# A change to a kernel

A Trainium2 kernel in raw Bass. Each change is traced through the code before it is run; then its result is given, and at the end why.

## The inputs

From the reference program:

~~~python
kernel_name = 'mk_sandwich_d1_jaxref_r4_343e3b'
_drawn_inputs = setup_inputs
def setup_inputs(seed: int=0):
    np.random.seed(seed)
    _w = jnp.asarray
    def _L0_attn_setup():
        import jax, jax.numpy as jnp
        import numpy as np
        H = 16
        G = 4
        THETA = 10000.0
        def _rope(x, cos, sin):
            x0 = x[..., ::2]
            x1 = x[..., 1::2]
            r0 = x0 * cos - x1 * sin
            r1 = x0 * sin + x1 * cos
            return jnp.stack([r0, r1], axis=-1).reshape(x.shape)
        key = jax.random.key(seed)
        ks = jax.random.split(key, 5)
        B, S, D = (2, 512, 256)
        return {'x': jax.random.normal(ks[0], (B, S, D), jnp.float32), 'Wq': jax.random.normal(ks[1], (D, D), jnp.float32) * 0.02, 'Wk': jax.random.normal(ks[2], (D, D // G), jnp.float32) * 0.02, 'Wv': jax.random.normal(ks[3], (D, D // G), jnp.float32) * 0.02, 'Wo': jax.random.normal(ks[4], (D, D), jnp.float32) * 0.02}
    _L0_attn_in = _L0_attn_setup()
    def _L0_ffn_setup():
        import jax, jax.numpy as jnp
        import numpy as np
        THRESH_FACTOR = 0.7
        def ternary_quantize(w):
            delta = THRESH_FACTOR * jnp.mean(jnp.abs(w))
            return jnp.where(w > delta, 1.0, jnp.where(w < -delta, -1.0, 0.0)).astype(w.dtype)
        key = jax.random.key(seed)
        k1, k2, k3 = jax.random.split(key, 3)
        B, S, D_IN, D_OUT = (8, 1024, 256, 256)
        inp = {'input': jax.random.normal(k1, (B, S, D_IN), dtype=jnp.float32), 'weight': jax.random.normal(k2, (D_OUT, D_IN), dtype=jnp.float32) * (1.0 / np.sqrt(D_IN)), 'alpha': jnp.ones((1,), dtype=jnp.float32), 'bias': jax.random.normal(k3, (D_OUT,), dtype=jnp.float32) * (1.0 / np.sqrt(D_IN))}
        return inp
    _L0_ffn_in = _L0_ffn_setup()
    _d = {'L0_attn_x': _L0_attn_in['x'], 'L0_attn_Wq': _L0_attn_in['Wq'], 'L0_attn_Wk': _L0_attn_in['Wk'], 'L0_attn_Wv': _L0_attn_in['Wv'], 'L0_attn_Wo': _L0_attn_in['Wo'], 'L0_ffn_weight': _L0_ffn_in['weight'], 'L0_ffn_alpha': _L0_ffn_in['alpha'], 'L0_ffn_bias': _L0_ffn_in['bias']}
    _x0 = _d['L0_attn_x']
    _d['L0_attn_x'] = jax.random.normal(jax.random.fold_in(jax.random.key(seed), 1), (8, 1024, 256), dtype=_x0.dtype)
    del _x0
    return _d
def setup_inputs(seed=0):
    import zlib
    import numpy as np
    out = dict(_drawn_inputs(seed))
    spreads = {}
    factors = {'L0_attn_Wq': 3.738, 'L0_attn_Wk': 3.697, 'L0_ffn_bias': 8.0}
    for name, (base, spread) in spreads.items():
        noise = np.random.default_rng([zlib.crc32(name.encode()), seed]).standard_normal(out[name].shape)
        drawn = base * np.exp(spread * noise) if base else spread * noise
        out[name] = jnp.asarray(drawn.astype(out[name].dtype))
    for name, factor in factors.items():
        out[name] = (out[name] * factor).astype(out[name].dtype)
    return out
~~~

## The kernel

This version passes the check below.

~~~python
import concourse.bass as bass
from concourse import mybir
from contextlib import ExitStack
F32 = mybir.dt.float32
BF16 = mybir.dt.bfloat16
ALU = mybir.AluOpType
ACT = mybir.ActivationFunctionType
AX = mybir.AxisListType
P = 128
B, S, D = 8, 1024, 256
H, HKV = 16, 4
G = H // HKV
HD = D // H
NPAIR = HD // 2
HALF = S // 2
KT = S // P
ST = HALF // P
DT = D // P
EPS = 1e-5
THETA = 10000.0
SCALE = float(D) ** -0.5
THRESH = 0.7
QPARTS = (0, 0, 1, 1, 0, 2)
KPARTS = (0, 1, 0, 1, 2, 0)
NBLK = len(QPARTS)
KROWS = NBLK * HD
MROWS = 2
RING = 3
PSLOTS = 4
LAG = 2
AHEAD = 2
STEPS = HKV * KT
LAST = B - 1
NGROUP = 2 * HKV
VCOLS = 32
PRO = {11: [("XT", 0, 0), ("XT", 1, 0)], 12: [("XT", 0, 1), ("XT", 1, 1)],
       13: [("K", 0)], 14: [("K", 1)], 15: [("V",)], 17: [("Q", 0, 0)], 18: [("Q", 0, 1)]}
PRO1 = {9: [("Q", 1, 0)], 10: [("Q", 1, 1)]}
EPI = {4: [("OT", 3)], 7: [("ONT", 0), ("ONT", 1)], 8: [("WO", 0)], 9: [("WO", 1)],
       22: [("HT", 0), ("HT", 1)], 23: [("FF", 0)], 24: [("FF", 1)]}
OWN = {12: [("OT", 0)], 20: [("OT", 1)], 28: [("OT", 2)]}
X_MOM, A_MOM, Y_MOM, F_MOM = (0, 1), (10, 1), (17, 2), (27, 2)
X_NORM, A_NORM, Y_NORM, BIAS, F_NORM = 8, 14, 19, 25, 29
K_ROT, Q_ROT, Q1_ROT = 16, 20, 11
K_SPLIT, Q_SPLIT, Q1_SPLIT = 18, 23, 20
K_STAGE = 23
ROT_OPS = (3, 6, 6)
ROT_ALL = sum(ROT_OPS)
SPLIT_OPS = (4, 6, 6)
SPLIT_ALL = sum(SPLIT_OPS)
class Half:
    def __init__(self, b, qc, scores=True, maxima=HKV, pro=None, pro1=None, epi=None, base=0, steps=STEPS,
                 load_x=None, flush=True, turn=True):
        self.b, self.qc = b, qc
        self.scores = scores
        self.maxima = maxima
        self.pro = pro
        self.pro1 = pro1
        self.epi = epi
        self.base = base
        self.steps = steps
        self.load_x = load_x
        self.flush = flush
        self.group0 = b * NGROUP + qc * HKV
        self.turn = turn
        self.place = {}
        n = 0
        for s in range(steps):
            if scores:
                for j in range(G):
                    self.place["ST", s, j] = n
                    n += 1
            for job in self.jobs(s):
                self.place[job] = n
                n += 1
        self.count = n
    def turns(self, s):
        if s % KT != 2:
            return False
        g = s // KT
        return self.turn if g == 0 else g <= self.maxima
    def jobs(self, s):
        out = [("MT", s // KT)] if self.turns(s) else []
        if self.pro is not None:
            out += PRO.get(s, [])
        if self.pro1 is not None:
            out += PRO1.get(s, [])
        if self.epi is not None:
            out += EPI.get(s, [])
        if self.scores:
            out += OWN.get(s, [])
        return out
    def done(self, *job):
        return self.base + self.place[job] + 1
def sandwich_kernel(nc, x, wq, wk, wv, wo, wf, alpha, bias, rope_q, rope_k, out):
    ctx = ExitStack()
    with ctx:
        def sb(name, shape, dt):
            return ctx.enter_context(nc.sbuf_tensor(name, shape, dt))
        def sem(name):
            return ctx.enter_context(nc.semaphore(name))
        q_rows = sb("q_rows", [KROWS + MROWS, 2, H, HALF], BF16)
        k_rows = sb("k_rows", [KROWS + MROWS, HKV, S], BF16)
        k_next = sb("k_next", [KROWS, HKV, S], BF16)
        q_parts = sb("q_parts", [P, 3, 2, 2, HALF], BF16)
        k_parts = sb("k_parts", [P, 3, HALF], BF16)
        probs = sb("probs", [P, PSLOTS, G, HALF], F32)
        v_next = sb("v_next", [P, KT, HKV * HD], F32)
        v_cols = sb("v_cols", [P, HKV, KT, VCOLS], F32)
        row_max = sb("row_max", [P, 2, G * ST], F32)
        max_parts = sb("max_parts", [P, 2, MROWS, G * ST], BF16)
        max_rows = sb("max_rows", [MROWS * G * ST, 2, P], BF16)
        x_in = sb("x_in", [P, KT, D], F32)
        xT = sb("xT", [P, DT, S], F32)
        rot_in = sb("rot_in", [P, 2, 2, HALF], F32)
        rot_mul = sb("rot_mul", [P, 4, HALF], F32)
        rot_out = sb("rot_out", [P, 2, HALF], F32)
        cs_q = sb("cs_q", [P, 2, S], F32)
        cs_k = sb("cs_k", [P, 2, HALF], F32)
        heads = sb("heads", [P, 2, HALF], F32)
        turned = sb("turned", [P, 2, ST, P], F32)
        inv_sum = sb("inv_sum", [P, 2, ST, G], F32)
        attn = sb("attn", [P, ST, D], F32)
        actT = sb("actT", [P, DT, HALF], F32)
        act = sb("act", [P, ST, D], F32)
        res = sb("res", [P, ST, D], F32)
        wq_in = sb("wq_in", [P, DT, D], F32)
        wk_in = sb("wk_in", [P, DT, HKV * HD], F32)
        wv_sb = sb("wv_sb", [P, DT, HKV * HD], F32)
        wq_sb = sb("wq_sb", [P, DT, 2, NPAIR, H], F32)
        wk_sb = sb("wk_sb", [P, DT, 2, NPAIR, HKV], F32)
        wo_sb = sb("wo_sb", [P, DT, D], F32)
        wf_in = sb("wf_in", [P, DT, D], F32)
        wf_tern = sb("wf_tern", [P, DT, D], F32)
        wf_neg = sb("wf_neg", [P, DT, D], F32)
        wfT = sb("wfT", [P, DT, D], F32)
        bias_sb = sb("bias_sb", [P, D], F32)
        alpha_sb = sb("alpha_sb", [P, 1], F32)
        abs_sum = sb("abs_sum", [P, 1], F32)
        delta = sb("delta", [P, 2], F32)
        ones = sb("ones", [P, P], F32)
        ident = sb("ident", [P, P], F32)
        ident_h = sb("ident_h", [P, P], BF16)
        m_half = sb("m_half", [P, KT], F32)
        def stats(name, n):
            return (sb(f"{name}_bn", [P, n, 6], F32), sb(f"{name}_mv", [P, n, 2], F32),
                    sb(f"{name}_nm", [P, n], F32), sb(f"{name}_ve", [P, n], F32),
                    sb(f"{name}_rs", [P, n], F32))
        st_x, st_a, st_y, st_f = stats("sx", KT), stats("sa", ST), stats("sy", ST), stats("sf", ST)
        ring = ctx.enter_context(nc.psum_tensor("ring", [P, RING, 512], F32))
        smax = ctx.enter_context(nc.psum_tensor("smax", [P, 2, 2, 512], F32))
        pv = ctx.enter_context(nc.psum_tensor("pv", [P, 512], F32))
        passed = sem("passed")
        proj_loaded = sem("proj_loaded")
        late_loaded = sem("late_loaded")
        consts = sem("consts")
        w_cols = sem("w_cols")
        w_prep = sem("w_prep")
        abs_done = sem("abs_done")
        x_loaded = sem("x_loaded")
        res_loaded = sem("res_loaded")
        ring_full = sem("ring_full")
        ring_read = sem("ring_read")
        max_full = sem("max_full")
        max_read = sem("max_read")
        max_split = sem("max_split")
        max_loaded = sem("max_loaded")
        pv_step = sem("pv_step")
        heads_read = sem("heads_read")
        v_ready = sem("v_ready")
        x_mom = sem("x_mom")
        a_mom = sem("a_mom")
        y_mom = sem("y_mom")
        f_mom = sem("f_mom")
        x_norm = sem("x_norm")
        a_norm = sem("a_norm")
        y_norm = sem("y_norm")
        f_norm = sem("f_norm")
        biased = sem("biased")
        rot_step = sem("rot_step")
        parts_step = sem("parts_step")
        q_loaded = [sem("q_loaded0"), sem("q_loaded1")]
        k_staged = sem("k_staged")
        k_loaded = [sem(f"k_loaded{g}") for g in range(HKV)]
        normed = sem("normed")
        stored = sem("stored")
        def schedule(half, eng, prepare=None):
            h = Half(0, 0, scores=False, maxima=0, pro=0, load_x=None, flush=False, turn=False)
            half(h)
            at = h.count
            if prepare:
                prepare(at)
            h = Half(0, 0, scores=False, maxima=AHEAD, base=at, steps=AHEAD * KT, load_x=1, pro1=0,
                     flush=False, turn=False)
            h.group0 = -AHEAD
            half(h)
            at += h.count
            h = Half(0, 0, pro=1, base=at, flush=False)
            half(h)
            at += h.count
            n1 = Half(0, 1, pro1=0, epi=(0, 0)).count
            n0 = Half(0, 0, pro=0, epi=(0, 0)).count
            with eng.Fori(0, B - 2) as b:
                base = b * (n1 + n0) + at
                half(Half(b, 1, pro1=b + 1, epi=(b, 0), base=base, load_x=b + 2))
                half(Half(b + 1, 0, pro=b + 2, epi=(b, 1), base=base + n1))
            at += (B - 2) * (n1 + n0)
            h = Half(B - 2, 1, pro1=LAST, epi=(B - 2, 0), base=at)
            half(h)
            at += h.count
            h = Half(LAST, 0, epi=(B - 2, 1), base=at)
            half(h)
            at += h.count
            h = Half(LAST, 1, epi=(LAST, 0), maxima=HKV - AHEAD, base=at)
            half(h)
            at += h.count
            h = Half(B, 0, scores=False, maxima=0, epi=(B - 1, 1), base=at, turn=False)
            half(h)
        def at_least(eng, s, value):
            if not isinstance(value, int) or value > 0:
                eng.wait_ge(s, value)
        block = ctx.enter_context(nc.Block())
        @block.sync
        def _(eng):
            eng.sem_inc(stored, RAISED)
            eng.dma_start(x_in[:, :, :], x[0, :, :].rearrange("(t p) d -> p t d", p=P)).then_inc(x_loaded, 16)
            for dst, src in ((wk_in, wk), (wq_in, wq), (wv_sb, wv)):
                eng.dma_start(dst[:, :, :], src.rearrange("(t p) n -> p t n", p=P)).then_inc(proj_loaded, 16)
            eng.dma_start(cs_k[:, :, :], rope_k).then_inc(proj_loaded, 16)
            eng.dma_start(cs_q[:, :, :], rope_q.rearrange("c p s -> p c s")).then_inc(proj_loaded, 16)
            for dst, src in ((wf_in, wf), (wo_sb, wo)):
                eng.dma_start(dst[:, :, :], src.rearrange("(t p) n -> p t n", p=P)).then_inc(late_loaded, 16)
            eng.dma_start(bias_sb[:, :], bias.partition_broadcast(P)).then_inc(late_loaded, 16)
            eng.dma_start(alpha_sb[:, :], alpha.partition_broadcast(P)).then_inc(late_loaded, 16)
            def load_q(b, qc):
                eng.wait_ge(parts_step, b * SPLIT_ALL + sum(SPLIT_OPS[:2 + qc]))
                for blk, part in enumerate(QPARTS):
                    for eo in range(2):
                        r = blk * HD + eo * NPAIR
                        eng.dma_start(q_rows[r:r + NPAIR, qc, :, :],
                                      q_parts[:, part, eo, qc, :]).then_inc(q_loaded[qc], 16)
            def stage_k(b):
                eng.wait_ge(parts_step, b * SPLIT_ALL + SPLIT_OPS[0])
                for g in range(HKV):
                    at_least(eng, k_loaded[g], b * 16)
                for blk, part in enumerate(KPARTS):
                    for a in range(2):
                        eng.dma_start(k_next[blk * HD:(blk + 1) * HD, :, a * HALF:(a + 1) * HALF],
                                      k_parts[a * P // 2:(a + 1) * P // 2, part, :]).then_inc(k_staged, 16)
            def take_k(b, g):
                eng.wait_ge(k_staged, (b + 1) * 16 * 2 * NBLK)
                eng.dma_start(k_rows[0:KROWS, g, :], k_next[:, g, :]).then_inc(k_loaded[g], 16)
            def load_res(b, qc):
                eng.wait_ge(stored, RAISED + (b * 2 + qc) * 16)
                eng.dma_start(res[:, :, :], x[bass.ds(b, 1), qc * HALF:(qc + 1) * HALF, :]
                              .rearrange("a (t p) d -> p (a t) d", p=P)).then_inc(res_loaded, 16)
            def half(h):
                if h.load_x is not None:
                    eng.wait_ge(ring_full, h.base)
                    eng.sem_inc(passed, 1)
                    eng.dma_start(x_in[:, :, :], x[bass.ds(h.load_x, 1), :, :]
                                  .rearrange("a (t p) d -> p (a t) d", p=P)).then_inc(x_loaded, 16)
                if h.epi is not None:
                    load_res(*h.epi)
                if h.scores or h.flush:
                    eng.wait_ge(ring_full, h.base)
                    eng.sem_inc(passed, 1)
                if h.scores and h.qc == 1 and h.b is not LAST:
                    load_q(h.b + 1, 0)
                if h.scores and h.qc == 0 and h.flush:
                    load_q(h.b, 1)
                    take_k(h.b, HKV - 1)
                if h.scores and h.qc == 0 and not h.flush:
                    load_q(0, 1)
                for s in range(h.steps):
                    if h.turns(s):
                        par = (h.qc * HKV + s // KT + 1) % 2 if h.scores else 0
                        eng.wait_ge(ring_read, h.done("MT", s // KT))
                        g, qc = ((h.qc * HKV + s // KT + 1) % HKV, (h.qc * HKV + s // KT + 1) // HKV % 2) \
                            if h.scores else (0, 0)
                        eng.dma_start(q_rows[KROWS:KROWS + MROWS, qc, g * G:(g + 1) * G, :],
                                      max_rows[:, par, :]).then_inc(max_loaded, 16)
                    if h.scores and h.qc == 1 and s % KT == 0 and s > 0 and h.b is not LAST:
                        eng.wait_ge(ring_full, h.done("ST", s - 1, G - 1))
                        take_k(h.b + 1, s // KT - 1)
                    if h.pro is not None and s == K_STAGE:
                        stage_k(h.pro)
                        if not h.scores:
                            for g in range(HKV):
                                take_k(0, g)
                    if h.epi is not None and s == STEPS - 1:
                        eb, eq = h.epi
                        eng.wait_ge(f_norm, RAISED + (eb * 2 + eq + 1) * (ST + 2))
                        eng.dma_start(out[bass.ds(eb, 1), eq * HALF:(eq + 1) * HALF, :]
                                      .rearrange("a (t p) d -> p (a t) d", p=P), res[:, :, :])\
                           .then_inc(stored, 16)
                if h.pro is not None and not h.scores:
                    load_q(0, 0)
            schedule(half, eng)
            eng.wait_ge(stored, RAISED + 2 * B * 16)
        @block.gpsimd
        def _(eng):
            for s in (x_norm, a_norm, y_norm, f_norm):
                eng.sem_inc(s, RAISED)
            eng.memset(ident[:, :], 0.0).then_inc(consts, 1)
            eng.memset(ident_h[:, :], 0.0).then_inc(consts, 1)
            eng.wait_ge(consts, 2)
            for m in (ident, ident_h):
                eng.affine_select(out=m[:, :], in_=m[:, :], compare_op=ALU.not_equal, fill=1.0, base=0,
                                  pattern=[[-1, P]], channel_multiplier=1).then_inc(consts, 1)
            eng.memset(ones[:, :], 1.0).then_inc(consts, 1)
            eng.memset(m_half[:, :], -0.5).then_inc(consts, 1)
            eng.wait_ge(consts, 6)
            eng.memset(k_rows[KROWS:KROWS + MROWS, :, :], -1.0).then_inc(consts, 1)
            eng.wait_ge(consts, 7)
            eng.memset(v_cols[:, :, :, :], 0.0).then_inc(consts, 1)
            eng.wait_ge(consts, 8)
            eng.memset(v_cols[:, :, :, HD:HD + 1], 1.0).then_inc(consts, 1)
            eng.wait_ge(consts, CONSTS)
            def normalise(dst, src, st, n, mom, norm, nth, per):
                _, _, nm, ve, rs = st
                eng.wait_ge(mom, (nth + 1) * (2 * n + 2))
                eng.tensor_tensor(rs[:, :], ve[:, :], m_half[:, 0:n], ALU.pow).then_inc(norm, 1)
                eng.wait_ge(norm, RAISED + nth * per + 1)
                eng.sem_inc(passed, 1)
                for t in range(n):
                    eng.tensor_scalar(dst[:, t, :], src[:, t, :], nm[:, t:t + 1], rs[:, t:t + 1],
                                      ALU.add, ALU.mult).then_inc(norm, 1)
            def rotate_k(h):
                own, other = rot_in[:, 0, 0, :], rot_in[:, 0, 1, :]
                eng.wait_ge(ring_read, h.done("K", 1))
                at_least(eng, rot_step, h.pro * ROT_ALL)
                eng.tensor_tensor(rot_mul[:, 0, :], own, cs_k[:, 0, :], ALU.mult).then_inc(rot_step, 1)
                eng.tensor_tensor(rot_mul[:, 1, :], other, cs_k[:, 1, :], ALU.mult).then_inc(rot_step, 1)
                eng.wait_ge(rot_step, h.pro * ROT_ALL + 2)
                at_least(eng, parts_step, h.pro * SPLIT_ALL)
                eng.tensor_tensor(rot_out[:, 0, :], rot_mul[:, 0, :], rot_mul[:, 1, :],
                                  ALU.add).then_inc(rot_step, 1)
            def rotate_q(h, row, a):
                cs = cs_q[:, :, a * HALF:(a + 1) * HALF]
                even, odd = rot_in[:, 1, 0, :], rot_in[:, 1, 1, :]
                before = row * ROT_ALL + sum(ROT_OPS[:a + 1])
                eng.wait_ge(ring_read, h.done("Q", a, 1))
                eng.wait_ge(rot_step, before)
                eng.tensor_tensor(rot_mul[:, 0, :], even, cs[:, 0, :], ALU.mult).then_inc(rot_step, 1)
                eng.tensor_tensor(rot_mul[:, 1, :], odd, cs[:, 1, :], ALU.mult).then_inc(rot_step, 1)
                eng.tensor_tensor(rot_mul[:, 2, :], even, cs[:, 1, :], ALU.mult).then_inc(rot_step, 1)
                eng.tensor_tensor(rot_mul[:, 3, :], odd, cs[:, 0, :], ALU.mult).then_inc(rot_step, 1)
                eng.wait_ge(rot_step, before + 4)
                eng.wait_ge(parts_step, row * SPLIT_ALL + sum(SPLIT_OPS[:a + 1]))
                eng.tensor_tensor(rot_out[:, 0, :], rot_mul[:, 0, :], rot_mul[:, 1, :],
                                  ALU.subtract).then_inc(rot_step, 1)
                eng.tensor_tensor(rot_out[:, 1, :], rot_mul[:, 2, :], rot_mul[:, 3, :],
                                  ALU.add).then_inc(rot_step, 1)
            def take_v(h, b, g):
                eng.sem_inc(passed, 1)
                eng.tensor_copy(v_cols[:, g, :, 0:HD], v_next[:, :, g * HD:(g + 1) * HD])\
                   .then_inc(v_ready, 1)
            def half(h):
                if h.epi is not None:
                    nth = h.epi[0] * 2 + h.epi[1]
                for s in range(h.steps):
                    if h.scores and h.flush and h.qc == 0 and s == 3:
                        eng.wait_ge(pv_step, h.group0 * KT)
                        take_v(h, h.b, HKV - 1)
                    if h.scores and h.qc == 1 and s % KT == 3 and s > KT and h.b is not LAST:
                        g = s // KT - 1
                        eng.wait_ge(pv_step, (h.group0 + g + 1) * KT)
                        take_v(h, h.b + 1, g)
                    if h.pro is not None and s == X_NORM:
                        normalise(x_in, x_in, st_x, KT, x_mom, x_norm, h.pro, KT + 1)
                    if h.pro is not None and s == K_ROT:
                        rotate_k(h)
                        if not h.scores:
                            eng.wait_ge(ring_read, h.done("V"))
                            for g in range(HKV):
                                take_v(h, 0, g)
                    if h.pro is not None and s == Q_ROT:
                        rotate_q(h, h.pro, 0)
                    if h.pro1 is not None and s == Q1_ROT:
                        rotate_q(h, h.pro1, 1)
                    if h.epi is not None and s == A_NORM:
                        normalise(act, act, st_a, ST, a_mom, a_norm, nth, ST + 2)
                        eng.wait_ge(a_norm, RAISED + nth * (ST + 2) + ST + 1)
                        eng.wait_ge(res_loaded, (nth + 1) * 16)
                        eng.tensor_tensor(res[:, :, :], res[:, :, :], act[:, :, :], ALU.add).then_inc(a_norm, 1)
                    if h.epi is not None and s == Y_NORM:
                        normalise(act, res, st_y, ST, y_mom, y_norm, nth, ST + 1)
                    if h.epi is not None and s == BIAS:
                        eng.wait_ge(ring_read, h.done("FF", 1))
                        for t in range(ST):
                            eng.tensor_tensor(act[:, t, :], act[:, t, :], bias_sb[:, :], ALU.add)\
                               .then_inc(biased, 1)
                    if h.epi is not None and s == F_NORM:
                        normalise(act, act, st_f, ST, f_mom, f_norm, nth, ST + 2)
                        eng.wait_ge(f_norm, RAISED + nth * (ST + 2) + ST + 1)
                        eng.tensor_tensor(res[:, :, :], res[:, :, :], act[:, :, :], ALU.add).then_inc(f_norm, 1)
            eng.wait_ge(proj_loaded, 5 * 16)
            eng.wait_ge(late_loaded, 4 * 16)
            schedule(half, eng)
        @block.scalar
        def _(eng):
            def prepare(at):
                eng.wait_ge(late_loaded, 4 * 16)
                eng.activation(wf_neg[:, :, :], wf_in[:, :, :], ACT.Abs, accum_out=abs_sum[:, :])\
                   .then_inc(abs_done, 1)
                eng.wait_ge(w_prep, WP_TURNED)
                eng.activation(wfT[:, 0, :], ring[:, 0, 0:D], ACT.Copy).then_inc(abs_done, 1)
                eng.activation(wfT[:, 1, :], ring[:, 0, D:2 * D], ACT.Copy).then_inc(abs_done, 1)
            def move(dst, src):
                eng.activation(dst, src, ACT.Copy).then_inc(ring_read, 1)
            def half(h):
                n = 0
                for s in range(h.steps):
                    if s % KT == LAG and ((s > LAG and h.scores) or (s == LAG and h.flush)):
                        read_heads(h, s // KT - 1)
                    if h.scores:
                        step = h.group0 * KT + s
                        at_least(eng, pv_step, step - PSLOTS + 1)
                        for j in range(G):
                            eng.wait_ge(ring_full, h.done("ST", s, j))
                            eng.activation(probs[:, s % PSLOTS, j, :], ring[:, n % RING, :], ACT.Exp,
                                           scale=SCALE).then_inc(ring_read, 1)
                            n += 1
                    for job in h.jobs(s):
                        kind, a = job[0], job[1:]
                        src = ring[:, n % RING, :]
                        eng.wait_ge(ring_full, h.done(*job))
                        if kind == "MT":
                            par = (h.qc * HKV + a[0] + 1) % 2 if h.scores else 0
                            at_least(eng, max_loaded, (h.group0 + a[0]) * 16)
                            move(max_rows[:, par, :], src[0:MROWS * G * ST, 0:P // 2].bitcast(BF16))
                        elif kind == "XT":
                            move(xT[:, a[0], a[1] * HALF:(a[1] + 1) * HALF], src)
                        elif kind == "K":
                            at_least(eng, rot_step, (h.pro - 1) * ROT_ALL + 2)
                            move(rot_in[:, 0, a[0], :], src)
                        elif kind == "Q":
                            row = h.pro1 if a[0] else h.pro
                            at_least(eng, rot_step, row * ROT_ALL + (7 if a[0] else -2))
                            move(rot_in[:, 1, a[1], :], src)
                        elif kind == "V":
                            at_least(eng, v_ready, h.pro * HKV)
                            move(v_next[:, :, :].rearrange("p t n -> p (t n)"), src)
                        elif kind == "OT":
                            nth = h.group0 + (a[0] if a[0] < 3 else -1)
                            at_least(eng, normed, (nth - 1) * 2)
                            move(turned[:, a[0] % 2, :, :].rearrange("p t n -> p (t n)"), src)
                        elif kind in ("ONT", "HT"):
                            move(actT[:, a[0], :], src)
                        elif kind == "WO":
                            eng.wait_ge(f_norm, RAISED + (h.epi[0] * 2 + h.epi[1]) * (ST + 2))
                            move(act[:, 2 * a[0]:2 * a[0] + 2, :].rearrange("p t n -> p (t n)"), src)
                        elif kind == "FF":
                            move(act[:, 2 * a[0]:2 * a[0] + 2, :].rearrange("p t n -> p (t n)"), src)
                        n += 1
            def read_heads(h, g):
                nth = h.group0 + g
                eng.wait_ge(pv_step, (nth + 1) * KT)
                eng.activation(heads[:, g % 2, :], pv[:, :], ACT.Copy).then_inc(heads_read, 1)
            schedule(half, eng, prepare)
        @block.tensor
        def _(eng):
            eng.wait_ge(consts, CONSTS)
            eng.wait_ge(proj_loaded, 5 * 16)
            eng.wait_ge(w_cols, 4 * DT)
            def prepare(at):
                eng.wait_ge(ring_read, at)
                eng.wait_ge(abs_done, 1)
                eng.matmul(ring[:, 1, 0:1], ones[:, :], abs_sum[:, :], start=True, stop=True)\
                   .then_inc(w_prep, 1)
                eng.wait_ge(w_prep, WP_TURNED - 1)
                for dt in range(DT):
                    for ot in range(DT):
                        mm = eng.transpose(ring[:, 0, dt * D + ot * P:dt * D + (ot + 1) * P],
                                           wf_tern[:, ot, dt * P:(dt + 1) * P], ident[:, :])
                mm.then_inc(w_prep, 1)
                eng.wait_ge(abs_done, 3)
            def maxima(h, g, unit):
                nth = h.group0 + g + AHEAD
                at = h.qc * HKV + g + (AHEAD if h.scores else 0)
                qc, kv = at // HKV % 2, at % HKV
                row = nth // NGROUP if isinstance(nth, int) else h.b + (at // NGROUP)
                if unit == 0:
                    eng.wait_ge(q_loaded[qc], (row + 1) * 16 * 2 * NBLK)
                    eng.wait_ge(k_loaded[kv], (row + 1) * 16)
                at_least(eng, max_read, nth * G * ST + unit - 1)
                j, qt = unit // ST, unit % ST
                for c in range(2):
                    mm = eng.matmul(smax[:, unit % 2, c, :],
                                    q_rows[0:KROWS, qc, kv * G + j, qt * P:(qt + 1) * P],
                                    k_rows[0:KROWS, kv, c * 512:(c + 1) * 512], start=True, stop=True)
                mm.then_inc(max_full, 1)
            def values(h, s):
                step = h.group0 * KT + s
                g, kt = s // KT % HKV, s % KT
                if kt == 0:
                    at_least(eng, heads_read, h.group0 + s // KT)
                    if h.qc == 0:
                        eng.wait_ge(v_ready, h.b * HKV + g + 1)
                if s >= 0:
                    eng.wait_ge(ring_read, h.done("ST", s, G - 1))
                else:
                    eng.wait_ge(ring_read, h.base)
                for j in range(G):
                    mm = eng.matmul(pv[j * VCOLS:(j + 1) * VCOLS, :], v_cols[:, g, kt, :],
                                    probs[:, s % PSLOTS, j, :], start=(kt == 0), stop=(kt == KT - 1),
                                    skip_group_check=True)
                mm.then_inc(pv_step, 1)
            def half(h):
                n = 0
                for s in range(h.steps):
                    g, kt = s // KT, s % KT
                    for j in range(G):
                        if j == 0 and h.scores and kt == 0:
                            eng.wait_ge(max_loaded, (h.group0 + g + 1) * 16)
                        if h.scores:
                            at_least(eng, ring_read, h.base + (n - RING + 1 if n >= RING else 0))
                            eng.matmul(ring[:, n % RING, :],
                                       k_rows[:, g, kt * P:(kt + 1) * P],
                                       q_rows[:, h.qc, g * G + j, :], start=True, stop=True)\
                               .then_inc(ring_full, 1)
                            n += 1
                        if j < 2 and g < h.maxima:
                            maxima(h, g, kt * 2 + j)
                    if (h.scores and s >= LAG) or (h.flush and s < LAG):
                        values(h, s - LAG)
                    for job in h.jobs(s):
                        kind, a = job[0], job[1:]
                        dst = ring[:, n % RING, :]
                        at_least(eng, ring_read, h.base + (n - RING + 1 if n >= RING else 0))
                        if kind == "MT":
                            nth = h.group0 + a[0] + 1
                            par = (h.qc * HKV + a[0] + 1) % 2 if h.scores else 0
                            eng.wait_ge(max_split, (nth + 1) * 2)
                            mm = eng.transpose(dst[0:MROWS * G * ST, 0:P // 2].bitcast(BF16),
                                               max_parts[:, par, :, :].rearrange("p m n -> p (m n)"),
                                               ident_h[:, :])
                        elif kind == "XT":
                            eng.wait_ge(x_norm, RAISED + (h.pro + 1) * (KT + 1))
                            for t in range(ST):
                                mm = eng.transpose(dst[:, t * P:(t + 1) * P],
                                                   x_in[:, a[1] * ST + t, a[0] * P:(a[0] + 1) * P],
                                                   ident[:, :])
                        elif kind == "K":
                            eng.wait_ge(ring_read, h.done("XT", 1, 1))
                            for dt in range(DT):
                                for half_of, eo in ((0, 0), (0, 1), (1, 0), (1, 1)):
                                    tile = (half_of * 2 + eo) * NPAIR * HKV
                                    mm = eng.matmul(dst[tile:tile + NPAIR * HKV, :],
                                                    wk_sb[:, dt, eo ^ a[0], :, :].rearrange("p i h -> p (i h)"),
                                                    xT[:, dt, half_of * HALF:(half_of + 1) * HALF],
                                                    start=(dt == 0), stop=(dt == DT - 1),
                                                    skip_group_check=True)
                        elif kind == "Q":
                            for dt in range(DT):
                                mm = eng.matmul(dst, wq_sb[:, dt, a[1], :, :].rearrange("p i h -> p (i h)"),
                                                xT[:, dt, a[0] * HALF:(a[0] + 1) * HALF],
                                                start=(dt == 0), stop=(dt == DT - 1))
                        elif kind == "V":
                            for t in range(KT):
                                for dt in range(DT):
                                    mm = eng.matmul(dst[:, t * HKV * HD:(t + 1) * HKV * HD],
                                                    xT[:, dt, t * P:(t + 1) * P], wv_sb[:, dt, :],
                                                    start=(dt == 0), stop=(dt == DT - 1))
                        elif kind == "OT":
                            nth = h.group0 + (a[0] if a[0] < 3 else -1)
                            eng.wait_ge(heads_read, nth + 1)
                            for t in range(ST):
                                mm = eng.transpose(dst[:, t * P:(t + 1) * P],
                                                   heads[:, a[0] % 2, t * P:(t + 1) * P], ident[:, :])
                        elif kind == "ONT":
                            eng.wait_ge(normed, h.group0 * 2)
                            for t in range(ST):
                                mm = eng.transpose(dst[:, t * P:(t + 1) * P],
                                                   attn[:, t, a[0] * P:(a[0] + 1) * P], ident[:, :])
                        elif kind == "HT":
                            eng.wait_ge(y_norm, RAISED + (h.epi[0] * 2 + h.epi[1] + 1) * (ST + 1))
                            for t in range(ST):
                                mm = eng.transpose(dst[:, t * P:(t + 1) * P],
                                                   act[:, t, a[0] * P:(a[0] + 1) * P], ident[:, :])
                        elif kind in ("WO", "FF"):
                            w = wo_sb if kind == "WO" else wfT
                            eng.wait_ge(ring_read, h.done("ONT" if kind == "WO" else "HT", 1))
                            for t in range(2):
                                for dt in range(DT):
                                    mm = eng.matmul(dst[:, t * D:(t + 1) * D],
                                                    actT[:, dt, (2 * a[0] + t) * P:(2 * a[0] + t + 1) * P],
                                                    w[:, dt, :], start=(dt == 0), stop=(dt == DT - 1))
                        mm.then_inc(ring_full, 1)
                        n += 1
            schedule(half, eng, prepare)
        @block.vector
        def _(eng):
            eng.wait_ge(proj_loaded, 5 * 16)
            for dt in range(DT):
                for eo in range(2):
                    eng.tensor_copy(wq_sb[:, dt, eo, :, :],
                                    wq_in[:, dt, :].rearrange("p (h i e) -> p e i h", h=H, e=2)[:, eo])\
                       .then_inc(w_cols, 1)
                    eng.tensor_copy(wk_sb[:, dt, eo, :, :],
                                    wk_in[:, dt, :].rearrange("p (h i e) -> p e i h", h=HKV, e=2)[:, eo])\
                       .then_inc(w_cols, 1)
            eng.wait_ge(consts, CONSTS)
            def prepare(at):
                eng.wait_ge(late_loaded, 4 * 16)
                eng.wait_ge(w_prep, 1)
                eng.tensor_scalar(delta[:, 0:1], ring[:, 1, 0:1], 1.0 / (D * D), THRESH, ALU.mult, ALU.mult)\
                   .then_inc(w_prep, 1)
                eng.wait_ge(w_prep, 2)
                eng.tensor_scalar(delta[:, 1:2], delta[:, 0:1], -1.0, None, ALU.mult).then_inc(w_prep, 1)
                eng.wait_ge(w_prep, 3)
                eng.tensor_scalar(wf_tern[:, :, :], wf_in[:, :, :], delta[:, 0:1], None, ALU.is_gt)\
                   .then_inc(w_prep, 1)
                eng.tensor_scalar(wf_neg[:, :, :], wf_in[:, :, :], delta[:, 1:2], None, ALU.is_lt)\
                   .then_inc(w_prep, 1)
                eng.wait_ge(w_prep, 5)
                eng.tensor_tensor(wf_tern[:, :, :], wf_tern[:, :, :], wf_neg[:, :, :], ALU.subtract)\
                   .then_inc(w_prep, 1)
                eng.wait_ge(w_prep, 6)
                eng.tensor_scalar(wf_tern[:, :, :], wf_tern[:, :, :], alpha_sb[:, 0:1], None, ALU.mult)\
                   .then_inc(w_prep, 1)
            def moments(src, st, n, mom, nth, t, tiles):
                bn, mv, nm, ve, _ = st
                at = nth * (2 * n + 2)
                for i in range(t, t + tiles):
                    eng.bn_stats(bn[:, i, :], src[:, i, :]).then_inc(mom, 1)
                if t + tiles == n:
                    eng.wait_ge(mom, at + n)
                    eng.sem_inc(passed, 1)
                    for i in range(n):
                        eng.bn_aggr(mv[:, i, :], bn[:, i, :]).then_inc(mom, 1)
                    eng.wait_ge(mom, at + 2 * n)
                    eng.tensor_scalar(nm[:, :], mv[:, :, 0], -1.0, None, ALU.mult).then_inc(mom, 1)
                    eng.tensor_scalar(ve[:, :], mv[:, :, 1], EPS, None, ALU.add).then_inc(mom, 1)
            def split_k(row, i):
                src, dst = rot_out[:, 0, :], [k_parts[:, m, :] for m in range(3)]
                before = row * SPLIT_ALL
                if i == 0:
                    eng.wait_ge(rot_step, row * ROT_ALL + ROT_OPS[0])
                    at_least(eng, k_staged, row * 16 * 2 * NBLK)
                    eng.tensor_copy(dst[0], src).then_inc(parts_step, 1)
                else:
                    eng.wait_ge(parts_step, before + i)
                    if i == 2:
                        eng.tensor_copy(dst[1], src).then_inc(parts_step, 1)
                    else:
                        out_ = src if i == 1 else dst[2]
                        eng.tensor_tensor(out_, src, dst[i // 2], ALU.subtract).then_inc(parts_step, 1)
            def split_q(row, a, i):
                src, dst = rot_out[:, :, :], [q_parts[:, m, :, a, :] for m in range(3)]
                before = row * SPLIT_ALL + sum(SPLIT_OPS[:a + 1])
                if i == 0:
                    eng.wait_ge(rot_step, row * ROT_ALL + sum(ROT_OPS[:a + 2]))
                    at_least(eng, q_loaded[a], row * 16 * 2 * NBLK)
                    eng.tensor_copy(dst[0], src).then_inc(parts_step, 1)
                elif i == 3:
                    eng.wait_ge(parts_step, before + 3)
                    eng.tensor_copy(dst[1], src).then_inc(parts_step, 1)
                else:
                    eo = (i - 1) % 3
                    eng.wait_ge(parts_step, before + i - eo)
                    out_ = src if i < 3 else dst[2]
                    eng.tensor_tensor(out_[:, eo, :], src[:, eo, :], dst[i // 3][:, eo, :], ALU.subtract)\
                       .then_inc(parts_step, 1)
            def due(s, when, n):
                first, tiles = when
                return ((s - first) * tiles, tiles) if first <= s < first + n // tiles else None
            def divide(h, g):
                nth = h.group0 + (g if g < 3 else -1)
                eng.wait_ge(ring_read, h.done("OT", g))
                if g == 0 and h.epi is not None:
                    eng.wait_ge(ring_full, h.done("ONT", 1))
                src = turned[:, g % 2, :, :].rearrange("p t (j c) -> p t j c", c=VCOLS)
                inv = inv_sum[:, g % 2, :, :]
                at_least(eng, normed, (nth - 1) * 2)
                eng.reciprocal(inv, src[:, :, :, HD]).then_inc(normed, 1)
                eng.wait_ge(normed, nth * 2 + 1)
                eng.tensor_tensor(attn[:, :, g * G * HD:(g + 1) * G * HD].rearrange("p t (j c) -> p t j c", c=HD),
                                  src[:, :, :, 0:HD], inv.unsqueeze(3).broadcast_to([P, ST, G, HD]),
                                  ALU.mult).then_inc(normed, 1)
            def reduce_max(h, g, unit):
                eng.wait_ge(max_full, (h.group0 + g + AHEAD) * G * ST + unit + 1)
                eng.tensor_reduce(row_max[:, g % 2, unit:unit + 1],
                                  smax[:, unit % 2, :, :].rearrange("p c n -> p (c n)"),
                                  AX.X, ALU.max).then_inc(max_read, 1)
            def split_max(h, g):
                nth, par = h.group0 + g + AHEAD, g % 2
                eng.wait_ge(max_read, (nth + 1) * G * ST)
                if h.scores:
                    eng.wait_ge(ring_full, h.done("MT", g))
                m1, m2 = max_parts[:, par, 0, :], max_parts[:, par, 1, :]
                eng.tensor_copy(m1, row_max[:, par, :]).then_inc(max_split, 1)
                eng.wait_ge(max_split, nth * 2 + 1)
                eng.tensor_tensor(m2, row_max[:, par, :], m1, ALU.subtract).then_inc(max_split, 1)
            def half(h):
                if h.epi is not None:
                    nth_epi = h.epi[0] * 2 + h.epi[1]
                for s in range(h.steps):
                    g, kt = s // KT, s % KT
                    if g < h.maxima:
                        if kt == 0:
                            at_least(eng, max_split, (h.group0 + g + AHEAD - 1) * 2)
                        reduce_max(h, g, 2 * kt)
                    if h.pro is not None:
                        if now := due(s, X_MOM, KT):
                            if now[0] == 0:
                                eng.wait_ge(x_loaded, (h.pro + 1) * 16)
                                eng.wait_ge(x_norm, RAISED + h.pro * (KT + 1))
                            moments(x_in, st_x, KT, x_mom, h.pro, *now)
                        if K_SPLIT <= s < K_SPLIT + SPLIT_OPS[0]:
                            split_k(h.pro, s - K_SPLIT)
                        if Q_SPLIT <= s < Q_SPLIT + SPLIT_OPS[1]:
                            split_q(h.pro, 0, s - Q_SPLIT)
                    if h.pro1 is not None and (Q1_SPLIT if h.scores else 10) <= s:
                        i = s - (Q1_SPLIT if h.scores else 10)
                        if i < SPLIT_OPS[2]:
                            split_q(h.pro1, 1, i)
                    if h.epi is not None:
                        if s == 5:
                            divide(h, 3)
                        if now := due(s, A_MOM, ST):
                            if now[0] == 0:
                                eng.wait_ge(a_norm, RAISED + nth_epi * (ST + 2))
                            eng.wait_ge(ring_read, h.done("WO", now[0] // 2))
                            moments(act, st_a, ST, a_mom, nth_epi, *now)
                        if now := due(s, Y_MOM, ST):
                            if now[0] == 0:
                                eng.wait_ge(a_norm, RAISED + (nth_epi + 1) * (ST + 2))
                                eng.wait_ge(y_norm, RAISED + nth_epi * (ST + 1))
                            moments(res, st_y, ST, y_mom, nth_epi, *now)
                        if now := due(s, F_MOM, ST):
                            if now[0] == 0:
                                eng.wait_ge(biased, (nth_epi + 1) * ST)
                                eng.wait_ge(f_norm, RAISED + nth_epi * (ST + 2))
                            moments(act, st_f, ST, f_mom, nth_epi, *now)
                    if h.scores and s in (13, 21, 29):
                        divide(h, s // KT - 1)
                    if g < h.maxima:
                        reduce_max(h, g, 2 * kt + 1)
                        if kt == KT - 1:
                            split_max(h, g)
            schedule(half, eng, prepare)
RAISED = 1
CONSTS = 9
WP_TURNED = 8
def rope_tables():
    import numpy as np
    inv = 1.0 / THETA ** (np.arange(0, D, 2, dtype=np.float32) / np.float32(D))
    ang = np.arange(S, dtype=np.float32)[None, :] * inv.astype(np.float32)[:, None]
    cs = np.stack([np.cos(ang), np.sin(ang)]).astype(np.float32)
    q = cs.reshape(2, H, NPAIR, S).transpose(0, 2, 1, 3).reshape(2, P, S)
    c, sn = (cs[i, :NPAIR].reshape(NPAIR, 2, HALF).transpose(1, 0, 2) for i in range(2))
    k = np.zeros((2, 2, NPAIR, HKV, 2, HALF), np.float32)
    k[:, :, :, :, 0] = c[:, None, :, None]
    k[:, 0, :, :, 1] = -sn[:, :, None]
    k[:, 1, :, :, 1] = sn[:, :, None]
    return np.ascontiguousarray(q), k.reshape(P, 2, HALF)
_INS = ["L0_attn_x", "L0_attn_Wq", "L0_attn_Wk", "L0_attn_Wv", "L0_attn_Wo", "L0_ffn_weight",
        "L0_ffn_alpha", "L0_ffn_bias"]
def kernel(**inputs):
    import numpy as np
    import concourse.bacc as bacc
    from concourse.bass_utils import run_bass_kernel_spmd as run
    nc = bacc.Bacc("TRN2", target_bir_lowering=False, num_devices=1)
    arrays = {f"in_{n}": np.ascontiguousarray(inputs[n]) for n in _INS}
    arrays["rope_q"], arrays["rope_k"] = rope_tables()
    args = [nc.dram_tensor(n, a.shape, F32, kind="ExternalInput").ap() for n, a in arrays.items()]
    out = nc.dram_tensor("out_0", (B, S, D), F32, kind="ExternalOutput").ap()
    sandwich_kernel(nc, *args, out)
    r = run(nc, [arrays], core_ids=[0])
    return r.results[0]["out_0"]
~~~

## The check

Each version is built for the chip and then run in the instruction-level simulator with its race detector on. The run must end, and the outputs must be finite and agree with the reference within bounds. A version can fail by a data race, a semaphore race, a deadlock, NaN or inf, wrong values, a read of memory that it has not written, or a refusal by the build. The simulator fills memory that was never written with NaN and refuses most reads of bytes that still belong to an earlier tile. The race detector takes semaphore waits and drains, with what follows from them, as order. Queue order serves between TensorE's matmuls and transposes, except in the row-tile case below; on another engine it does not order a compute instruction's write after an earlier compute instruction's read, whatever the distance. It also counts as data races, when nothing orders them, two engines on one PSUM bank and 32-partition quadrant, reads included; two matmuls from different row tiles of one tiling mode into one bank and quadrant; and two Pool instructions in which different Q7 cores both read or both write the same 16 partitions, the cores being counted from each operand's start partition. A wait on an engine's compute instruction covers its earlier compute instructions. Most reads of SBUF or PSUM bytes last written under another tensor's name are refused, padding included.

## Change 1, to the kernel above

~~~diff
--- before.py
+++ after.py
@@ -35,14 +35,16 @@
 VCOLS = 32
 PRO = {11: [("XT", 0, 0), ("XT", 1, 0)], 12: [("XT", 0, 1), ("XT", 1, 1)],
        13: [("K", 0)], 14: [("K", 1)], 15: [("V",)], 17: [("Q", 0, 0)], 18: [("Q", 0, 1)]}
-PRO1 = {9: [("Q", 1, 0)], 10: [("Q", 1, 1)]}
+PRO1 = {5: [("Q", 1, 0)], 6: [("Q", 1, 1)]}
 EPI = {4: [("OT", 3)], 7: [("ONT", 0), ("ONT", 1)], 8: [("WO", 0)], 9: [("WO", 1)],
        22: [("HT", 0), ("HT", 1)], 23: [("FF", 0)], 24: [("FF", 1)]}
 OWN = {12: [("OT", 0)], 20: [("OT", 1)], 28: [("OT", 2)]}
-X_MOM, A_MOM, Y_MOM, F_MOM = (0, 1), (10, 1), (17, 2), (27, 2)
-X_NORM, A_NORM, Y_NORM, BIAS, F_NORM = 8, 14, 19, 25, 29
-K_ROT, Q_ROT, Q1_ROT = 16, 20, 11
-K_SPLIT, Q_SPLIT, Q1_SPLIT = 18, 23, 20
+X_MOM, A_MOM, Y_MOM, F_MOM = (1, 1), (10, 1), (17, 2), (27, 2)
+X_NORM, A_NORM, Y_NORM, BIAS, F_NORM = 9, 14, 19, 25, 29
+K_ROT, Q_ROT, Q1_ROT = 16, 20, 7
+K_SPLIT, Q_SPLIT, Q1_SPLIT = 19, 0, 19
+Q_LOAD = Q_SPLIT + 7
+Q_SPLIT0 = 24
 K_STAGE = 23
 ROT_OPS = (3, 6, 6)
 ROT_ALL = sum(ROT_OPS)
@@ -265,14 +267,14 @@
                 if h.scores or h.flush:
                     eng.wait_ge(ring_full, h.base)
                     eng.sem_inc(passed, 1)
-                if h.scores and h.qc == 1 and h.b is not LAST:
-                    load_q(h.b + 1, 0)
                 if h.scores and h.qc == 0 and h.flush:
                     load_q(h.b, 1)
                     take_k(h.b, HKV - 1)
                 if h.scores and h.qc == 0 and not h.flush:
                     load_q(0, 1)
                 for s in range(h.steps):
+                    if s == Q_LOAD and h.scores and h.pro1 is not None:
+                        load_q(h.pro1, 0)
                     if h.turns(s):
                         par = (h.qc * HKV + s // KT + 1) % 2 if h.scores else 0
                         eng.wait_ge(ring_read, h.done("MT", s // KT))
@@ -521,8 +523,8 @@
                                        q_rows[:, h.qc, g * G + j, :], start=True, stop=True)\
                                .then_inc(ring_full, 1)
                             n += 1
-                        if j < 2 and g < h.maxima:
-                            maxima(h, g, kt * 2 + j)
+                        if j in (0, 2) and g < h.maxima:
+                            maxima(h, g, kt * 2 + j // 2)
                     if (h.scores and s >= LAG) or (h.flush and s < LAG):
                         values(h, s - LAG)
                     for job in h.jobs(s):
@@ -702,6 +704,9 @@
                         if kt == 0:
                             at_least(eng, max_split, (h.group0 + g + AHEAD - 1) * 2)
                         reduce_max(h, g, 2 * kt)
+                        reduce_max(h, g, 2 * kt + 1)
+                        if kt == KT - 1:
+                            split_max(h, g)
                     if h.pro is not None:
                         if now := due(s, X_MOM, KT):
                             if now[0] == 0:
@@ -710,12 +715,14 @@
                             moments(x_in, st_x, KT, x_mom, h.pro, *now)
                         if K_SPLIT <= s < K_SPLIT + SPLIT_OPS[0]:
                             split_k(h.pro, s - K_SPLIT)
-                        if Q_SPLIT <= s < Q_SPLIT + SPLIT_OPS[1]:
-                            split_q(h.pro, 0, s - Q_SPLIT)
-                    if h.pro1 is not None and (Q1_SPLIT if h.scores else 10) <= s:
-                        i = s - (Q1_SPLIT if h.scores else 10)
-                        if i < SPLIT_OPS[2]:
-                            split_q(h.pro1, 1, i)
+                        if not h.scores and Q_SPLIT0 <= s < Q_SPLIT0 + SPLIT_OPS[1]:
+                            split_q(h.pro, 0, s - Q_SPLIT0)
+                    if h.pro1 is not None:
+                        if h.scores and Q_SPLIT <= s < Q_SPLIT + SPLIT_OPS[1]:
+                            split_q(h.pro1, 0, s - Q_SPLIT)
+                        first = Q1_SPLIT if h.scores else Q1_ROT + 2
+                        if first <= s < first + SPLIT_OPS[2]:
+                            split_q(h.pro1, 1, s - first)
                     if h.epi is not None:
                         if s == 5:
                             divide(h, 3)
@@ -736,10 +743,6 @@
                             moments(act, st_f, ST, f_mom, nth_epi, *now)
                     if h.scores and s in (13, 21, 29):
                         divide(h, s // KT - 1)
-                    if g < h.maxima:
-                        reduce_max(h, g, 2 * kt + 1)
-                        if kt == KT - 1:
-                            split_max(h, g)
             schedule(half, eng, prepare)
 RAISED = 1
 CONSTS = 9
~~~

### Trace

1. The diff, in order.
   - `PRO1` moves the Q(1) jobs from steps 9, 10 to 5, 6 (ring slots, `ring_full`/`ring_read` counts).
   - `X_MOM`/`X_NORM` move one step later, to 1..8 and 9 (`x_in`, `x_mom`, `x_norm`).
   - `Q1_ROT` 11 to 7, `K_SPLIT` 18 to 19, `Q_SPLIT` 23 to 0, `Q1_SPLIT` 20 to 19; new `Q_LOAD` = 7 and `Q_SPLIT0` = 24 (`rot_in`, `rot_out`, `k_parts`, `q_parts`, `rot_step`, `parts_step`).
   - Sync: `load_q(.., 0)` moves from the start of a qc=1 half to its step 7, with `h.pro1` as row.
   - Tensor: the second maxima unit goes after j=2 instead of j=1 (`smax`, `max_full`, `max_read`).
   - Vector: both `reduce_max` calls and `split_max` run at the head of the step; the a=0 split of a scores half runs in the following qc=1 half; the late block is removed.

2. Ring counts. All engines build `place` from the same `jobs`, and n1 and n0 are computed from `Half(...).count`. `PRO1` still holds two jobs. Steps 5 and 6 lie between `OT 3` at 4 and `ONT` at 7, and both exist in the short half of 16 steps. Tensor and scalar walk `jobs(s)` with the same n, so slots n % 3 still match. Counts are preserved.

3. Is every row split exactly once? Row 0, a=0: the first half has scores False and splits at 24..29, `parts_step` 4 to 10. Row 0, a=1: the second half uses first = `Q1_ROT + 2` = 9, steps 9..14, to 16. Row 1, a=0: `Half(0, 0, pro=1)` only does K at 19..22, to 20; the loop's `Half(0, 1, pro1=1)` splits a=0 at 0..5, to 26, and a=1 at 19..24, to 32. A middle row b+2 has its K split in `Half(b+1, 0, pro=b+2)` and its Q splits in the next trip's `pro1`. Row 7 has K in the last trip and Q in `Half(B-2, 1, pro1=LAST)`. `Half(LAST, 1)` has no `pro1`. None is lost or doubled, and the order K, Q0, Q1 matches `SPLIT_OPS`.

4. Can `rot_out` be overwritten while its a=0 split waits across the half boundary? The next Pool writer is `rotate_q(h, h.pro1, 1)` at step 7. It has `eng.wait_ge(parts_step, row * SPLIT_ALL + sum(SPLIT_OPS[:a + 1]))`, 26 for row 1, reached by Vector at step 5. Its first four products touch only `rot_mul`, after `rot_step` reached row*15+9. The following `rotate_k` waits `parts_step` at pro*16. The lifetime is longer, but each overwrite is gated.

5. Can `rot_in[:, 1]` be replaced too early by the earlier Q(1) move? Scalar waits `rot_step` at row*15+7, that is three K operations plus four a=0 products. Pool makes the last of those at step 20 of the preceding half without needing that row's Q split. For row 0 this is 7, reached in the first half. Pool then waits for `ring_read` of `("Q", 1, 1)` before reading the new data. No unsatisfied value arises.

6. Is `xT` the right row at steps 5, 6? XT for row b+1 ran in the preceding half at 11, 12, and K waited on its reads. The next XT comes in the next qc=0 half at 11; its scalar move waits on that `ring_full`, which is later in tensor order than the Q matmuls. The Trainium skill states that matmuls complete in program order. The same row remains visible.

7. Does the later `load_q` lose a guard on `q_rows`? The qc=1 half still performs `eng.wait_ge(ring_full, h.base)` before its loop, so all qc=0 scores and the qc=0 maxima of the old row are complete. At step 7 it waits `parts_step` at row*16+10, 26 for row 1, supplied at Vector step 5. The first consumer is maxima at g=2: at = 4+2+2 = 8, hence qc 0, kv 0, row b+1, at step 16 with a `q_loaded[0]` wait of (row+1)*192. The MT rows 96..97 for qc 0 are disjoint from rows 0..95. The row index `h.pro1` equals the former `h.b + 1`.

8. Can the splits overwrite `q_parts` while DMAs read it? At i=0, a=0 waits `q_loaded[0]` at row*192, all twelve DMAs of the preceding row; these were already consumed by maxima. The new load cannot issue before `parts_step` reaches this row's a=0 end. For a=1, `load_q(h.b, 1)` was issued in the qc=0 half and is waited on at step 19. In `split_q`, i=1,2 wait for before+1, i=3 for before+3, i=4,5 for before+4. Thus the in-place subtraction does not rely on Vector queue order, and the DMA counts are full totals rather than intermediate ones.

9. Do the moved reductions make a cycle? Tensor unit u waits for u-1 reads within the group, so it needs u-2 consumed. At step 0, units 0 and 1 need the preceding group's last reads at most; Vector reads both. At step 5, units 10 and 11 need units 8 and 9, read at Vector step 4. Step 7 needs 12 and 13, read at step 6. Vector step s now requires tensor j=2 of step s, which needs scalar reads through the jobs of s-1.
   - XT at 11 needs Pool step 9, which needs Vector step 8.
   - ONT at 7 needs `divide(h, 3)` from Vector step 5; that needs OT at 4.
   - WO at 8 needs the previous half's Pool normalisation.
   - HT at 22 needs Y moments at 17, 18 and Pool 19.
   - Pool at 20 waits for K split ending at Vector 22, before BIAS at 25 and F moments at 27.
   Each dependency points to an earlier step, or to Vector work that does not need the waiting job.

10. Is `split_max` safe at the head? At kt=7 it waits for all 16 reads and, with scores, for MT g at step 8g+2, already earlier than 8g+7. With scores it therefore overwrites only a parity of `max_parts` that an earlier MT has already read. The second operation waits for `nth * 2 + 1`. `row_max` reuse at kt=0 keeps its `max_split` wait. The two `smax` units use different bank pairs, and writes to a used pair wait for its read. The removed block's three calls are all retained.

11. Do x statistics still fit? `due` covers 1..8 for eight tiles, closes moments at 8, and retains both `x_loaded` and old `x_norm` waits. Pool step 9 waits for 18 increments per row, and XT waits for nine `x_norm` increments. Stage K at 23 waits for the four K splits from 19..22. In the first half this precedes the Q split and final `load_q(0, 0)`; no sync wait needs a DMA behind itself.

12. Forecast: the version should pass. The riskiest new access is `rot_out` read at steps 0..5 of the next half; `rotate_q`'s wait on `parts_step` row*16+10 closes it. The delayed `q_rows` write is closed by the `ring_full` base wait and `q_loaded`. Remaining doubt concerns a long cross-engine cycle, though the traced chains progress.

Verdict before the run: it passes the check (chance of passing: 90 in 100).

### Result

The version passed the check.

## Why change 1 passed

A near version deadlocked:

~~~text
DeadlockException: Deadlock detected!
simulate(): machine quiescent with 24 timeline(s) still parked — deadlock:
  core 0 I-3896: parked on SemWait { wait: SyncWait { sync_type: semaphore, id: 105, ant_name: Some("w_prep"), wait_mode: sem_ge_imm, wait_value: Some(7), wait_reg: None }, receive_overhead_ns: 29 }
  core 0 I-458: parked on SemWait { wait: SyncWait { sync_type: semaphore, id: 128, ant_name: Some("parts_step"), wait_mode: sem_ge_imm, wait_value: Some(4), wait_reg: None }, receive_overhead_ns: 35 }
[cut]
~~~

From that version to this one:

~~~diff
--- before.py
+++ after.py
@@ -45,4 +45,5 @@
 K_SPLIT, Q_SPLIT, Q1_SPLIT = 19, 0, 19
 Q_LOAD = Q_SPLIT + 7
+Q_SPLIT0 = 24
 K_STAGE = 23
 ROT_OPS = (3, 6, 6)
@@ -715,6 +716,6 @@
                         if K_SPLIT <= s < K_SPLIT + SPLIT_OPS[0]:
                             split_k(h.pro, s - K_SPLIT)
-                        if not h.scores and 0 <= s - Q_ROT - 1 < SPLIT_OPS[1]:
-                            split_q(h.pro, 0, s - Q_ROT - 1)
+                        if not h.scores and Q_SPLIT0 <= s < Q_SPLIT0 + SPLIT_OPS[1]:
+                            split_q(h.pro, 0, s - Q_SPLIT0)
                     if h.pro1 is not None:
                         if h.scores and Q_SPLIT <= s < Q_SPLIT + SPLIT_OPS[1]:
~~~

The easiest place to break is the first half, where one Vector queue splits both K and Q of row 0. `K_SPLIT` is now 19, so `split_k` i=0..3 runs at steps 19 to 22 and brings `parts_step` to 4. Pool's `rotate_q` waits for that count (`row * SPLIT_ALL + sum(SPLIT_OPS[:a + 1])`, 4 for row 0, a=0) before it writes `rot_out` and lifts `rot_step` from 7 to 9. `split_q` i=0 waits for `rot_step` 9. `Q_SPLIT0 = 24` puts it at step 24, after the last K split, so the chain advances.

The near version used `s - Q_ROT - 1`, which starts `split_q` at step 21. There Vector issues `split_k` i=2 and then waits for `rot_step` 9. `parts_step` stands at 3; its fourth increment is at step 22, behind that wait. The message's I-458 is parked on `parts_step` 4: likely Pool's `rotate_q`, though `stage_k` in the sync block waits for the same value. I-3896, on `w_prep` 7, is likely TensorE in `prepare`, since Vector never reached its own `prepare`.

In scores halves the a=0 split moves to the next qc=1 half. Pool's next `rotate_q` waits for `parts_step` row*16+10 before rewriting `rot_out`, and `load_q` waits for the same count. The rule comes from the code: a wait must not stand ahead of the increment it needs on one queue.

The trace in hindsight. The forecast was right. Steps 3, 4 and 9 decide it: the first-half splits at 24..29, the K split ending at Vector step 22 and the gate on `rot_out`. Step 9 says that Pool at 20 waits for the K split, and step 3 gives the places of both splits, but no step states that `split_q` i=0 at step 21 or earlier would block the fourth K increment; step 11 places it only against `stage_k`. Step 10 is false in "The removed block's three calls are all retained": the removed block has two calls, one `reduce_max` and one `split_max`. Both are kept, so its finding stands. The result settles, in the simulator, the doubt in step 12 about a long cross-engine cycle. The chip is not run.

To carry over. When splits on one engine's queue are moved to other steps, list every wait there with the increment that feeds it through the other engines, and check that none of those increments stands later on the same queue. Do this separately for the first half, where the K and Q splits share one pass.
